# A change to a kernel

A Trainium2 kernel in raw Bass. Each change is traced through the code before it is run; then its result is given, and at the end why.

## The reference

~~~python
import numpy as np
import jax
import jax.numpy as jnp
def _softmax(x, axis=-1):
    return jax.nn.softmax(x, axis=axis)
def _gelu(x):
    return jax.nn.gelu(x, approximate=True)
def _silu(x):
    return jax.nn.silu(x)
def _sigmoid(x):
    return jax.nn.sigmoid(x)
def _layernorm(x, axis=-1, eps=1e-05):
    m = jnp.mean(x, axis=axis, keepdims=True)
    v = jnp.var(x, axis=axis, keepdims=True)
    return (x - m) / jnp.sqrt(v + eps)
def _scatter_add(tgt, idx, src, axis=0):
    return tgt.at[idx].add(src)
def _segment_sum(src, seg, n):
    return jax.ops.segment_sum(src, seg, n)
kernel_name = 'mk_adj_resnorm_d2_adj_r2_b5f724'
def setup_inputs(seed: int=0):
    np.random.seed(seed)
    _w = jnp.asarray
    def _rec_inputs():
        import jax
        import jax.numpy as jnp
        _gk = jax.random.key(seed)
        x = -0.0005207 + 1.001 * jax.random.normal(jax.random.fold_in(_gk, 1), (64, 128, 256), jnp.float32)
        _a = jax.random.bernoulli(jax.random.fold_in(_gk, 2), 0.0625, (64, 128, 128))
        adj = _a.astype(jnp.int32)
        return (x, adj)
    x, adj = _rec_inputs()
    def _L0_gnn_setup():
        import jax, jax.numpy as jnp
        import numpy as np
        NEG_INF = -1e+30
        NEG_SLOPE = 0.2
        key = jax.random.key(seed)
        k1, k2, k3, k4, k5 = jax.random.split(key, 5)
        B, N, D, H = (2, 1024, 256, 8)
        k = D // H
        return {'x': jax.random.normal(k1, (B, N, D), dtype=jnp.float32), 'A': jax.random.randint(k2, (B, N, N), 0, 2, dtype=jnp.int32), 'W_proj': jax.random.normal(k3, (D, D), dtype=jnp.float32) * (1.0 / np.sqrt(D)), 'W_att': jax.random.normal(k4, (H, 2 * k), dtype=jnp.float32) * (1.0 / np.sqrt(2 * k)), 'b_att': jax.random.normal(k5, (H,), dtype=jnp.float32) * 0.01}
    _L0_gnn_all = _L0_gnn_setup()
    _L0_gnn_in = {k: v for k, v in _L0_gnn_all.items() if k in ('W_proj', 'W_att', 'b_att')}
    del _L0_gnn_all
    def _L1_gnn_setup():
        import jax, jax.numpy as jnp
        import numpy as np
        L = 3
        D = 256
        B, N = (8, 512)
        EPS = 1e-05
        def layernorm(x, gamma, beta):
            mu = jnp.mean(x, axis=-1, keepdims=True)
            var = jnp.var(x, axis=-1, keepdims=True)
            return (x - mu) * jax.lax.rsqrt(var + EPS) * gamma + beta
        key = jax.random.key(seed)
        ks = jax.random.split(key, 12)
        s = 1.0 / np.sqrt(D)
        node_features = jax.random.normal(ks[0], (B, N, D), dtype=jnp.float32)
        adjacency_matrix = jax.random.randint(ks[1], (B, N, N), 0, 2, dtype=jnp.int32)
        return {'node_features': node_features, 'adjacency_matrix': adjacency_matrix, 'attn_w': jax.random.normal(ks[2], (L, 2 * D), dtype=jnp.float32) * (1.0 / np.sqrt(2 * D)), 'attn_b': jax.random.normal(ks[3], (L,), dtype=jnp.float32) * 0.01, 'W1': jax.random.normal(ks[4], (L, D, 4 * D), dtype=jnp.float32) * s, 'b1': jnp.zeros((L, 4 * D), dtype=jnp.float32), 'W2': jax.random.normal(ks[5], (L, 4 * D, D), dtype=jnp.float32) * (1.0 / np.sqrt(4 * D)), 'b2': jnp.zeros((L, D), dtype=jnp.float32), 'g1': jnp.ones((L, D), dtype=jnp.float32), 'beta1': jnp.zeros((L, D), dtype=jnp.float32), 'g2': jnp.ones((L, D), dtype=jnp.float32), 'beta2': jnp.zeros((L, D), dtype=jnp.float32)}
    _L1_gnn_all = _L1_gnn_setup()
    _L1_gnn_in = {k: v for k, v in _L1_gnn_all.items() if k in ('attn_w', 'attn_b', 'W1', 'b1', 'W2', 'b2', 'g1', 'beta1', 'g2', 'beta2')}
    del _L1_gnn_all
    return {'x': x, 'adj': adj, 'L0_gnn_W_proj': _L0_gnn_in['W_proj'], 'L0_gnn_W_att': _L0_gnn_in['W_att'], 'L0_gnn_b_att': _L0_gnn_in['b_att'], 'L1_gnn_attn_w': _L1_gnn_in['attn_w'], 'L1_gnn_attn_b': _L1_gnn_in['attn_b'], 'L1_gnn_W1': _L1_gnn_in['W1'], 'L1_gnn_b1': _L1_gnn_in['b1'], 'L1_gnn_W2': _L1_gnn_in['W2'], 'L1_gnn_b2': _L1_gnn_in['b2'], 'L1_gnn_g1': _L1_gnn_in['g1'], 'L1_gnn_beta1': _L1_gnn_in['beta1'], 'L1_gnn_g2': _L1_gnn_in['g2'], 'L1_gnn_beta2': _L1_gnn_in['beta2']}
def reference(x, adj, L0_gnn_W_proj, L0_gnn_W_att, L0_gnn_b_att, L1_gnn_attn_w, L1_gnn_attn_b, L1_gnn_W1, L1_gnn_b1, L1_gnn_W2, L1_gnn_b2, L1_gnn_g1, L1_gnn_beta1, L1_gnn_g2, L1_gnn_beta2):
    import jax
    import jax.numpy as jnp
    def _L0_gnn_ref(x, A, W_proj, W_att, b_att):
        import jax, jax.numpy as jnp
        import numpy as np
        NEG_INF = -1e+30
        NEG_SLOPE = 0.2
        B, N, _ = x.shape
        H, two_k = W_att.shape
        k = two_k // 2
        xp = jnp.einsum('bnd,do->bno', x, W_proj)
        xh = xp.reshape(B, N, H, k).transpose(0, 2, 1, 3)
        a_src = jnp.einsum('bhnk,hk->bhn', xh, W_att[:, :k])
        a_dst = jnp.einsum('bhnk,hk->bhn', xh, W_att[:, k:])
        scores = a_src[:, :, :, None] + a_dst[:, :, None, :] + b_att[None, :, None, None]
        scores = jax.nn.leaky_relu(scores, negative_slope=NEG_SLOPE)
        mask = (A > 0)[:, None, :, :]
        scores = jnp.where(mask, scores, NEG_INF)
        att = jax.nn.softmax(scores, axis=-1)
        out = jax.nn.relu(jnp.einsum('bhij,bhjk->bhik', att, xh))
        return out.transpose(0, 2, 1, 3).reshape(B, N, H * k)
    def _L1_gnn_ref(node_features, adjacency_matrix, attn_w, attn_b, W1, b1, W2, b2, g1, beta1, g2, beta2):
        import jax, jax.numpy as jnp
        import numpy as np
        L = 3
        D = 256
        B, N = (8, 512)
        EPS = 1e-05
        def layernorm(x, gamma, beta):
            mu = jnp.mean(x, axis=-1, keepdims=True)
            var = jnp.var(x, axis=-1, keepdims=True)
            return (x - mu) * jax.lax.rsqrt(var + EPS) * gamma + beta
        n = adjacency_matrix.shape[-1]
        mask = adjacency_matrix.astype(jnp.float32) + jnp.eye(n, dtype=jnp.float32) > 0
        x = node_features
        d = x.shape[-1]
        for l in range(attn_w.shape[0]):
            si = x @ attn_w[l, :d]
            sj = x @ attn_w[l, d:]
            scores = si[:, :, None] + sj[:, None, :] + attn_b[l]
            scores = jnp.where(scores >= 0, scores, 0.2 * scores)
            scores = jnp.where(mask, scores, -jnp.inf)
            attn = jax.nn.softmax(scores, axis=-1)
            agg = jnp.einsum('bij,bjd->bid', attn, x)
            h = layernorm(x + agg, g1[l], beta1[l])
            ff = jax.nn.gelu(h @ W1[l] + b1[l], approximate=False) @ W2[l] + b2[l]
            x = layernorm(h + ff, g2[l], beta2[l])
        return x
    x = _layernorm(x + _L0_gnn_ref(x, adj, L0_gnn_W_proj, L0_gnn_W_att, L0_gnn_b_att), axis=-1)
    x = _layernorm(x + _L1_gnn_ref(x, adj, L1_gnn_attn_w, L1_gnn_attn_b, L1_gnn_W1, L1_gnn_b1, L1_gnn_W2, L1_gnn_b2, L1_gnn_g1, L1_gnn_beta1, L1_gnn_g2, L1_gnn_beta2), axis=-1)
    return x
_drawn_inputs = setup_inputs
def setup_inputs(seed=0):
    import zlib
    import numpy as np
    out = dict(_drawn_inputs(seed))
    spreads = {'L1_gnn_b1': (0.0, 0.1),
     'L1_gnn_b2': (0.0, 0.1),
     'L1_gnn_g1': (1.0, 0.2),
     'L1_gnn_beta1': (0.0, 0.1),
     'L1_gnn_g2': (1.0, 0.2),
     'L1_gnn_beta2': (0.0, 0.1)}
    factors = {'L0_gnn_b_att': 53.979, 'L1_gnn_attn_b': 64.0}
    for name, (base, spread) in spreads.items():
        noise = np.random.default_rng([zlib.crc32(name.encode()), seed]).standard_normal(out[name].shape)
        drawn = base * np.exp(spread * noise) if base else spread * noise
        out[name] = jnp.asarray(drawn.astype(out[name].dtype))
    for name, factor in factors.items():
        out[name] = (out[name] * factor).astype(out[name].dtype)
    return out
~~~

## The kernel

This version passes the check below. Parts that the changes do not touch are left out, as marked.

~~~python
from contextlib import ExitStack
from itertools import cycle
import concourse.bass as bass
from concourse import mybir
F32 = mybir.dt.float32
F32R = mybir.dt.float32r
BF16 = mybir.dt.bfloat16
I32 = mybir.dt.int32
ALU = mybir.AluOpType
ACT = mybir.ActivationFunctionType
AX_X = mybir.AxisListType.X
EPS = 1e-5
SLOPE = 0.2
MASKED = -(2.0 ** 100)
def graph_network(nc, x, adj, w_proj, w_att, b_att, attn_w, attn_b, W1, b1, W2, b2,
                  g1, beta1, g2, beta2, out):
    B, N, D = x.shape
    H, K2 = w_att.shape
    KH = K2 // 2
    L = attn_w.shape[0]
    F = W1.shape[2]
    P = N
    G = 4
    S = 2
    TURNS = B // (G * S)
    KD = D // P
    FT = F // P
    NG = G * N
    assert P == 128 and NG == 512 and H * KH == D and KD == 2
    SLOTS = S * L
    HF = FT // 2
    R = 2
    assert (SLOTS * FT) % R == 0
    SPAN = 3 * FT
    X_AT = [g for g in range(G)]
    SCORE_AT = [5 + 4 * (h // 2) + h % 2 for h in range(H)]
    EXP_AT = [8 + 4 * p for p in range(H // 2)]
    TURN_AT = [11 + 4 * (h // 2) + h % 2 for h in range(H - 2)] + [21, 22]
    TAKE_AT = [TURN_AT[2 * p + 1] + 2 for p in range(H // 2)]
    bank_uses = sorted([(at, "x", g) for g, at in enumerate(X_AT)] +
                       [(at, "score", h) for h, at in enumerate(SCORE_AT)] +
                       [(at, "probs", h) for h, at in enumerate(TURN_AT)])
    USES = len(bank_uses)
    use_index = {(kind, i): j for j, (_, kind, i) in enumerate(bank_uses)}
    SD_AT, SCORES_AT, PROBS_AT, SUM_AT = 2, 3, 5, 6
    KEEP_AT = 5
    END_AT = 4
    with ExitStack() as ctx:
        def sb(name, shape, dt=F32):
            return ctx.enter_context(nc.sbuf_tensor(name, shape, dt))
        def sem(name):
            return ctx.enter_context(nc.semaphore(name))
        w1_hi, w1_lo = (sb(f"w1_{p}", [P, L, KD, F], F32R) for p in ("hi", "lo"))
        w2_hi, w2_lo = (sb(f"w2_{p}", [P, L, FT, D], F32R) for p in ("hi", "lo"))
        PW = D + 2 * H
# ... lines 56 to 61 left out
        NB, NK = L * FT, L * KD
# ... lines 63 to 71 left out
        MARKS = 16
# ... lines 73 to 76 left out
        x0 = sb("x0", [P, S, G, D])
        xs = sb("xs", [P, S, G, D])
        final = sb("final", [P, G, D])
# ... lines 80 to 91 left out
        sd = sb("sd", [P, 2 * G])
        rows1 = sb("rows1", [32 + 2 * G, P], F32R)
        top0 = sb("top0", [P, 4, G])
        top1 = sb("top1", [P, G])
        row_max0, row_max1, neg_max0, neg_max1 = (sb(k, [P, G]) for k in
                                                  ("row_max0", "row_max1", "neg_max0", "neg_max1"))
        sums0 = sb("sums0", [P, 2, G, 2])
        sums1 = sb("sums1", [P, G])
        recip0 = sb("recip0", [P, G, 2])
        recip1 = sb("recip1", [P, G])
        NORMS = ("l0", "n1", "n2", "end")
        stats = {k: sb(f"stats_{k}", [P, G, 6]) for k in NORMS}
        meanvar = {k: sb(f"meanvar_{k}", [P, G, 2]) for k in NORMS}
# ... lines 105 to 112 left out
        b2_b = xs[:, 0, 0:L, :]
        bank = [ctx.enter_context(nc.psum_tensor(f"bank{i}", [P, 512], F32)) for i in range(8)]
        U0, U1, V0, V1, Z, T, HB, HO = bank
        up_bank = [U0, U1]
        down_bank = [V0, V0, V1, V1]
        agg_bank = [Z, Z, T, T]
        HI_BY_ACT = 8
        def half(bank_, g):
            return bank_[:, (g % 2) * D:(g % 2) * D + D]
        s_rows = sem("rows_loaded")
        s_consts = sem("consts_loaded")
        s_batt = sem("head_bias_loaded")
        s_wp = sem("proj_loaded")
# ... lines 126 to 150 left out
        s_recip0 = sem("pair_recip")
# ... lines 152 to 164 left out
        s_pT_hi = sem("probsT_hi")
        s_pT_lo = sem("probsT_lo")
# ... lines 167 to 181 left out
        s_aff = sem("x_ready")
        s_sum = {k: sem(f"{k}_sum") for k in NORMS}
# ... lines 184 to 188 left out
        s_out = sem("out_stored")
        PER = {"l0": S, "n1": SLOTS, "n2": SLOTS, "end": S}
        block = ctx.enter_context(nc.Block())
        def f32(ap):
            return ap.bitcast(F32)
        def spread(ap, shape):
            return ap.broadcast_to(shape)
        def wait_after_start(engine, semaphore, value):
            if not (isinstance(value, int) and value <= 0):
                engine.wait_ge(semaphore, value)
        def vector_waits(dve, semaphore, value):
            dve.wait_ge(semaphore, value)
            dve.memset(dve_mark[:, next(dve_marks)], 0.0)
        def pool_waits(pool, semaphore, value):
# ... lines 203 to 213 left out
        def stage_flat(b):
            return stage[b % 2].rearrange("p a n -> p (a n)")
# ... lines 216 to 221 left out
        def _(sp):
# ... lines 223 to 242 left out
            def store(it, d, s):
                g0 = it * (S * G) + (d * S + s) * G
                sp.wait_ge(s_norm["end"], it * (S * G) + (d * S + s + 1) * G)
                sp.dma_start(out[bass.ds(g0, G), :, :].rearrange("g p d -> p g d"), final[:, :, :])\
                  .then_inc(s_out, 16)
            def load_next(it, d, s):
                if s == 0:
# ... lines 250 to 267 left out
            for d in (TURNS - 2, TURNS - 1):
                for s in range(S):
                    store(0, d, s)
            sp.wait_ge(s_out, 16 * S * TURNS)
        @block.gpsimd
        def _(pool):
# ... lines 274 to 293 left out
            def edges(t, s):
                wait_after_start(pool, s_h_w, t * (S * H) - (S - 1 - s) * H)
                pool_waits(pool, s_adj, t * (16 * S) + 16 * (s + 1))
                pool.tensor_scalar(edge0[:, s, :, :], adj_in[:, :, :], 0.0, MASKED, ALU.is_le, ALU.mult)\
                    .then_inc(s_edge0, 1)
            def self_edges(t, s):
                pool.wait_ge(s_edge0, t * S + s + 1)
                wait_after_start(pool, s_w, t * SLOTS - (S - 1 - s))
                pool.tensor_tensor(edge1[:, s, :, :], edge0[:, s, :, :],
                                   spread(off_diag[:, :].rearrange("p (o n) -> p o n", o=1), [P, G, N]),
                                   ALU.mult).then_inc(s_edge1, 1)
            def inverse_root(t, kind, n):
                pool.wait_ge(s_eps[kind], t * PER[kind] + n + 1)
                pool.tensor_tensor(rstd[kind][:, :], vareps[kind][:, :], half_neg[:, :], ALU.pow)\
                    .then_inc(s_rstd[kind], 1)
            def residual(t, n, g):
# ... lines 310 to 313 left out
                pool.wait_ge(s_res_step, t * (SLOTS * G) + n * G + g + 1)
                pool.tensor_tensor(xs[:, s, g, :], xs[:, s, g, :], shift1[:, l, :], ALU.add).then_inc(s_res, 1)
            def affine(t, n, g):
                l, s = n // S, n % S
# ... lines 318 to 324 left out
                pool.tensor_tensor(xs[:, s, g, :], xs[:, s, g, :], shift2[:, l, :], ALU.add)\
                    .then_inc(s_aff, 1)
            def slot(t, n, ff=True, before=True, after=True):
                pt, pn = (t, n - 1) if n else (t - 1, SLOTS - 1)
                if ff:
                    residual(t, n, 0)
                    if before:
                        inverse_root(pt, "n2", pn)
                    if n == 0:
                        inverse_root(t, "l0", 1)
                    if n == 3 and after:
                        inverse_root(t + 1, "l0", 0)
                    for g in range(1, G):
                        residual(t, n, g)
                    if before:
                        for g in range(G):
                            affine(pt, pn, g)
                        if pn >= SLOTS - S:
                            inverse_root(pt, "end", pn - (SLOTS - S))
                elif n == 3:
                    inverse_root(t + 1, "l0", 0)
                if after and n % 3 == 0:
                    edges(t + 1, n // 3)
                if after and n in (4, 5):
                    self_edges(t + 1, n - 4)
                if (ff and n + 1 < SLOTS) or (n + 1 == SLOTS and after):
                    mt, m = (t, n + 1) if n + 1 < SLOTS else (t + 1, 0)
                    inverse_root(mt, "n1", m)
            for n in range(SLOTS):
                slot(-1, n, ff=False, before=False)
            slot(0, 0, before=False)
            with pool.Fori(0, TURNS - 2) as it:
                for n in range(1, SLOTS):
# ... lines 358 to 368 left out
        def _(act):
# ... lines 370 to 398 left out
                act.activation(xh_hi[:, g, :], HO[:, 0:D], ACT.Copy).then_inc(s_xh_hi, 1)
            def head_exp(t, s, h):
                act.wait_ge(s_h_w, t * (S * H) + s * H + h + 1)
                for g in range(G):
                    c = slice(g * P, (g + 1) * P)
                    ins = act.activation(w0[:, h % 4, c], w0[:, h % 4, c], ACT.Exp, bias=top0[:, h % 4, g:g + 1],
                                         accum_out=sums0[:, h // 2 % 2, g, h % 2:h % 2 + 1])
                ins.then_inc(s_h_p, 1)
            def head_probsT_hi(t, s, h):
                act.wait_ge(s_hb, t * (S * USES) + s * USES + use_index["probs", h] + 1)
                act.activation(hT_hi[:, :], HB[:, :], ACT.Copy).then_inc(s_hT_hi, 1)
            def keep(t, s):
                act.wait_ge(s_xa_lo, t * SLOTS + s + 1)
                wait_after_start(act, s_sum["end"], t * (S * G) - (S - 1 - s) * G)
                act.activation(x0[:, s, :, :], xin[:, s, :, :], ACT.Copy).then_inc(s_kept, 1)
            def sdT_hi(t, m):
                act.wait_ge(s_sdT, t * SLOTS + m + 1)
                act.activation(rows1[0:2 * G, :], T[0:2 * G, 0:P], ACT.Copy).then_inc(s_sdT_hi, 1)
            def exponential(t, m):
                act.wait_ge(s_w, t * SLOTS + m + 1)
                for g in range(G):
                    c = slice(g * P, (g + 1) * P)
                    ins = act.activation(w1[:, c], w1[:, c], ACT.Exp, bias=top1[:, g:g + 1],
                                         accum_out=sums1[:, g:g + 1])
                ins.then_inc(s_p, 1)
            def probsT_hi(t, m):
                act.wait_ge(s_pT, t * SLOTS + m + 1)
                act.activation(nT_hi[:, 0, :], T[:, :], ACT.Copy).then_inc(s_pT_hi, 1)
# ... lines 427 to 430 left out
            def heads_step(t, s, step):
                for g in range(G):
                    if step == X_AT[g] + 1:
                        xT_hi(t, s, g)
                    if step == X_AT[g] + 2:
                        xh_parts(t, s, g)
                for h in range(H):
                    if step == TURN_AT[h] + 1:
                        head_probsT_hi(t, s, h)
                    if step == EXP_AT[h // 2]:
                        head_exp(t, s, h)
            def slot(t, n, ff=True, after=True):
                has_m = (ff and n + 1 < SLOTS) or (n + 1 == SLOTS and after)
                mt, m = (t, n + 1) if n + 1 < SLOTS else (t + 1, 0)
                for f in range(FT):
                    if ff:
                        e = n * FT + f
                        act.wait_ge(s_up, t * (SLOTS * FT) + e + 1)
                        b = bias1[:, (n // S) * FT + f:(n // S) * FT + f + 1]
                        wait_after_start(act, s_g_lo, t * (SLOTS * FT) + e - 1)
                        act.activation(g_full[:, f % 2, :], up_bank[f % 2][:, :], ACT.Gelu, bias=b)\
                           .then_inc(s_g, 1)
                        if f < HI_BY_ACT:
                            wait_after_start(act, s_down, t * (SLOTS * FT) + e - R + 1)
                            act.activation(G_hi[:, e % R, :], up_bank[f % 2][:, :], ACT.Gelu, bias=b)\
                               .then_inc(s_g_hi, 1)
                    if after:
                        heads_step(t + 1, n // 3, n % 3 * FT + f)
                    if has_m:
                        if f == SD_AT + 1:
                            sdT_hi(mt, m)
                        if f == PROBS_AT:
                            exponential(mt, m)
                        if f == PROBS_AT + 1:
                            probsT_hi(mt, m)
                    if f == KEEP_AT and n == 0 and ff:
                        keep(t, 1)
                    if f == KEEP_AT and n + 1 == SLOTS and after:
                        keep(t + 1, 0)
                if has_m:
                    nT_hi_parts(mt, m)
# ... lines 472 to 483 left out
        def _(pe):
# ... lines 485 to 527 left out
            def head_scores(t, s, h):
# ... lines 529 to 531 left out
                K = 32 + 2 * H
# ... lines 533 to 545 left out
            def head_sum(t, s, h):
                pe.wait_ge(s_hb_read, t * (S * USES) + s * USES + use_index["probs", h] + 1)
                pair = h // 2
                if pair and h % 2 == 0:
                    pe.wait_ge(s_taken, (t * S + s) * (H // 2) + pair)
                for g in range(G):
                    c = slice(g * P, (g + 1) * P)
# ... lines 553 to 556 left out
                mm.then_inc(s_head, 1)
            def heads_step(t, s, step):
                for g in range(G):
                    if step == X_AT[g] + 1:
                        project(t, s, g)
                for h in range(H):
                    if step == TURN_AT[h] + 1:
                        head_sum(t, s, h)
                for at, kind, i in bank_uses:
                    if step == at:
                        {"x": turn_x, "score": head_scores, "probs": turn_head}[kind](t, s, i)
            def turn_sd(t, m):
                pe.wait_ge(s_sd, t * (SLOTS * G) + (m + 1) * G)
                pe.transpose(T[0:2 * G, 0:P], sd[:, :], ident[:, :]).then_inc(s_sdT, 1)
            def scores(t, m):
                pe.wait_ge(s_sdT_lo, t * SLOTS + m + 1)
                K = 32 + 2 * G
                for g in range(G):
                    c = slice(g * P, (g + 1) * P)
                    pe.matmul(Z[:, c], spread(sel[0:K, G + g:G + g + 1], [K, P]), rows1[:, :], start=True, stop=False)
                    mm = pe.matmul(Z[:, c], rows1[:, :], spread(sel[0:K, g:g + 1], [K, P]), start=False, stop=True)
                mm.then_inc(s_z, 1)
            def turn_probs(t, m):
                pe.wait_ge(s_p, t * SLOTS + m + 1)
                for g in range(G):
                    c = slice(g * P, (g + 1) * P)
                    ins = pe.transpose(T[:, c], w1[:, c], ident[:, :])
                ins.then_inc(s_pT, 1)
            def aggregate(t, m, graphs):
                pe.wait_ge(s_xa_lo, t * SLOTS + m + 1)
                pe.wait_ge(s_pT_lo, t * SLOTS + m + 1)
                for g in graphs:
                    c = slice(g * P, (g + 1) * P)
                    split_matmul(half(agg_bank[g], g), nT_hi[:, 0, c], nT_lo[:, 0, c],
                                 xa_hi[:, g, :], xa_lo[:, g, :], True, True).then_inc(s_agg, 1)
            def turn_norm(t, m):
                for k in range(KD):
                    for g in range(G):
                        if k == 0:
                            pe.wait_ge(s_norm["n1"], t * (SLOTS * G) + m * G + g + 1)
                        ins = pe.transpose([Z, T][k][:, g * P:(g + 1) * P],
                                           xs[:, m % S, g, k * P:(k + 1) * P], ident[:, :])
                    ins.then_inc(s_nT, 1)
            def up(t, n, f):
                l = n // S
                e = n * FT + f
                c = slice(f * P, (f + 1) * P)
                if f == 0:
                    pe.wait_ge(s_nT_lo, t * (SLOTS * KD) + n * KD + 1)
                wait_after_start(pe, s_g_hi, t * (SLOTS * FT) + e - 1)
                for k in range(KD):
                    if f == 0 and k == KD - 1:
                        pe.wait_ge(s_nT_lo, t * (SLOTS * KD) + (n + 1) * KD)
                    mm = split_matmul(up_bank[f % 2][:, :], w1_hi[:, l, k, c], w1_lo[:, l, k, c],
                                      nT_hi[:, k, :], nT_lo[:, k, :], k == 0, k == KD - 1)
                mm.then_inc(s_up, 1)
            def down(t, n, f):
                l = n // S
                e = n * FT + f
                if f == 0:
                    wait_after_start(pe, s_sum["n2"], t * (SLOTS * G) + n * G)
                pe.wait_ge(s_g_lo, t * (SLOTS * FT) + e + 1)
                for g in range(G):
                    c = slice(g * P, (g + 1) * P)
                    mm = split_matmul(half(down_bank[g], g), G_hi[:, e % R, c], G_lo[:, e % R, c],
                                      w2_hi[:, l, f, :], w2_lo[:, l, f, :], f == 0 and g % 2 == 0, f == FT - 1 and g % 2 == 1)
                mm.then_inc(s_down, 1)
            def slot(t, n, ff=True, after=True):
                has_m = (ff and n + 1 < SLOTS) or (n + 1 == SLOTS and after)
                mt, m = (t, n + 1) if n + 1 < SLOTS else (t + 1, 0)
                if ff:
                    up(t, n, 0)
                    up(t, n, 1)
                for f in range(FT):
                    if ff:
                        if f + 2 < FT:
                            up(t, n, f + 2)
                        down(t, n, f)
                    if after:
                        heads_step(t + 1, n // 3, n % 3 * FT + f)
                    if has_m:
                        if f == SD_AT:
                            turn_sd(mt, m)
                        if f == SCORES_AT:
                            scores(mt, m)
                        if f == PROBS_AT:
                            turn_probs(mt, m)
                        if f == SUM_AT:
                            aggregate(mt, m, range(0, 2))
                        if f == SUM_AT + 1:
                            aggregate(mt, m, range(2, G))
                if has_m:
                    turn_norm(mt, m)
            for n in range(SLOTS):
                slot(-1, n, ff=False)
            slot(0, 0)
            with pe.Fori(0, TURNS - 2) as it:
                for n in range(1, SLOTS):
# ... lines 655 to 661 left out
        def _(dve):
# ... lines 663 to 724 left out
            def head_exponents(t, s, h):
# ... lines 726 to 736 left out
                dve.wait_ge(s_h_max, count)
                dve.tensor_scalar(neg_max0[:, :], row_max0[:, :], -1.0, None, ALU.mult).then_inc(s_h_neg, 1)
                dve.wait_ge(s_h_neg, count)
                dve.scalar_tensor_tensor(top0[:, h % 4, :], neg_max0[:, :], SLOPE, neg_max0[:, :],
                                         ALU.mult, ALU.min).then_inc(s_hb_read, 1)
                dve.scalar_tensor_tensor(w, w, SLOPE, w, ALU.mult, ALU.max).then_inc(s_h_w, 1)
            def head_probsT_lo(t, s, h):
                dve.wait_ge(s_hT_hi, t * (S * H) + s * H + h + 1)
                low_part(hT_lo[:, :], HB[:, :], hT_hi[:, :]).then_inc(s_hb_read, 1)
            def take_pair(t, s, pair):
                count = (t * S + s) * (H // 2) + pair + 1
                dve.wait_ge(s_head, t * (S * H) + s * H + 2 * pair + 2)
                dve.reciprocal(recip0[:, :, :], sums0[:, pair % 2, :, :]).then_inc(s_recip0, 1)
                dve.wait_ge(s_recip0, count)
                o = (pair % 2) * D
                sums = HO[:, o:o + D]
                dve.tensor_tensor(sums.rearrange("p (x c) -> p x c", c=KH), sums.rearrange("p (x c) -> p x c", c=KH),
                                  spread(recip0[:, :, :].rearrange("p g (i o) -> p (g i) o", o=1), [P, 2 * G, KH]),
                                  ALU.mult).then_inc(s_scaled, 1)
                dve.wait_ge(s_scaled, count)
                c = slice(2 * pair * KH, 2 * (pair + 1) * KH)
                dve.scalar_tensor_tensor(xin[:, s, :, c], sums.rearrange("p (g c) -> p g c", g=G), 0.0,
                                         xin[:, s, :, c], ALU.max, ALU.add).then_inc(s_taken, 1)
            def row_stats(t, kind, n, g, rows, done, count):
                dve.wait_ge(done, count)
                dve.bn_stats(stats[kind][:, g, :], rows).then_inc(s_stat[kind], 1)
            def mean_var(t, kind, n):
                for g in range(G):
                    if g == 0:
                        vector_waits(dve, s_stat[kind], t * (PER[kind] * G) + (n + 1) * G)
                    ins = dve.bn_aggr(meanvar[kind][:, g, :], stats[kind][:, g, :])
                ins.then_inc(s_var[kind], 1)
                dve.wait_ge(s_var[kind], t * PER[kind] + n + 1)
                dve.tensor_scalar(vareps[kind][:, :], meanvar[kind][:, :, 1], EPS, None, ALU.add)\
                   .then_inc(s_eps[kind], 1)
            def normalize(t, kind, n, g, rows):
                if g == 0:
                    dve.wait_ge(s_rstd[kind], t * PER[kind] + n + 1)
                dve.tensor_scalar(rows, rows, meanvar[kind][:, g, 0:1], rstd[kind][:, g:g + 1],
                                  ALU.subtract, ALU.mult).then_inc(s_norm[kind], 1)
            def heads_stats(t, s):
                for g in range(G):
                    row_stats(t, "l0", s, g, xin[:, s, g, :], s_taken, (t * S + s + 1) * (H // 2))
                mean_var(t, "l0", s)
            def heads_norm(t, s):
                for g in range(G):
                    normalize(t, "l0", s, g, xin[:, s, g, :])
            def heads_step(t, s, step):
                for pair in range(H // 2):
                    if step == TAKE_AT[pair]:
                        take_pair(t, s, pair)
                for g in range(G):
                    if step == X_AT[g] + 2:
                        xh_parts(t, s, g)
                for at, kind, i in bank_uses:
                    if step == at + 1:
                        {"x": xT_lo, "score": head_exponents, "probs": head_probsT_lo}[kind](t, s, i)
            def gelu_parts(t, n, f):
                e = n * FT + f
                count = t * (SLOTS * FT) + e + 1
                if f >= HI_BY_ACT:
                    dve.wait_ge(s_g, count)
                    wait_after_start(dve, s_down, count - R)
                    dve.tensor_copy(G_hi[:, e % R, :], g_full[:, f % 2, :]).then_inc(s_g_hi, 1)
                dve.wait_ge(s_g_hi, count)
                low_part(G_lo[:, e % R, :], g_full[:, f % 2, :], G_hi[:, e % R, :]).then_inc(s_g_lo, 1)
            def src_dst(t, m, g):
                l, s = m // S, m % S
                rows = (xin if l == 0 else xs)[:, s, g, :]
                if l == 0:
                    dve.wait_ge(s_norm["l0"], t * (S * G) + s * G + g + 1)
                else:
                    dve.wait_ge(s_norm["n2"], t * (SLOTS * G) + (m - S) * G + g + 1)
                if g:
                    dve.wait_ge(s_sd, t * (SLOTS * G) + m * G + g)
                dve.tensor_tensor_reduce(out=w1[:, 0:D], in0=rows, in1=attw[:, l, 0:D], scale=1.0,
                                         scalar=attb[:, l:l + 1], op0=ALU.mult, op1=ALU.add,
                                         accum_out=sd[:, g:g + 1])
                dve.tensor_tensor_reduce(out=w1[:, D:2 * D], in0=rows, in1=attw[:, l, D:2 * D], scale=1.0,
                                         scalar=0.0, op0=ALU.mult, op1=ALU.add,
                                         accum_out=sd[:, G + g:G + g + 1]).then_inc(s_sd, 1)
            def sdT_lo(t, m):
                dve.wait_ge(s_sdT_hi, t * SLOTS + m + 1)
                low_part(rows1[32:32 + 2 * G, :], T[0:2 * G, 0:P], rows1[0:2 * G, :]).then_inc(s_sdT_lo, 1)
            def xa_parts(t, m):
                l, s = m // S, m % S
                src = (xin if l == 0 else xs)[:, s, :, :]
                if l == 0:
                    dve.wait_ge(s_norm["l0"], t * (S * G) + (s + 1) * G)
                else:
                    dve.wait_ge(s_aff, t * (SLOTS * G) + (m - S + 1) * G)
                wait_after_start(dve, s_agg, t * (SLOTS * G) + m * G)
                dve.tensor_copy(xa_hi[:, :, :], src).then_inc(s_xa_hi, 1)
                dve.wait_ge(s_xa_hi, t * SLOTS + m + 1)
                low_part(xa_lo[:, :, :], src, xa_hi[:, :, :]).then_inc(s_xa_lo, 1)
            def exponents(t, m):
                count = t * SLOTS + m + 1
                if m < S:
                    vector_waits(dve, s_edge1, t * S + m + 1)
                vector_waits(dve, s_z, count)
                for g in range(G):
                    c = slice(g * P, (g + 1) * P)
                    ins = dve.tensor_tensor_reduce(out=w1[:, c], in0=Z[:, c], in1=edge1[:, m % S, g, :], scale=1.0,
                                                   scalar=-3.0e38, op0=ALU.add, op1=ALU.max,
                                                   accum_out=row_max1[:, g:g + 1])
                ins.then_inc(s_max, 1)
                dve.wait_ge(s_max, count)
                dve.tensor_scalar(neg_max1[:, :], row_max1[:, :], -1.0, None, ALU.mult).then_inc(s_neg, 1)
                dve.wait_ge(s_neg, count)
                dve.scalar_tensor_tensor(top1[:, :], neg_max1[:, :], SLOPE, neg_max1[:, :], ALU.mult, ALU.min)
                dve.scalar_tensor_tensor(w1[:, :], w1[:, :], SLOPE, w1[:, :], ALU.mult, ALU.max).then_inc(s_w, 1)
            def probsT_lo(t, m):
                dve.wait_ge(s_pT_hi, t * SLOTS + m + 1)
                low_part(nT_lo[:, 0, :], T[:, :], nT_hi[:, 0, :]).then_inc(s_pT_lo, 1)
            def attention_sums(t, m, graphs):
                l, s = m // S, m % S
                if 0 in graphs:
                    if l == 0:
                        dve.wait_ge(s_kept, t * S + m + 1)
                    dve.wait_ge(s_p, t * SLOTS + m + 1)
                    dve.reciprocal(recip1[:, :], sums1[:, :]).then_inc(s_recip, 1)
                    dve.wait_ge(s_recip, t * SLOTS + m + 1)
                dve.wait_ge(s_agg, t * (SLOTS * G) + m * G + graphs[-1] + 1)
                for g in graphs:
                    dve.scalar_tensor_tensor(xs[:, s, g, :], half(agg_bank[g], g), recip1[:, g:g + 1],
                                             (x0 if l == 0 else xs)[:, s, g, :], ALU.mult, ALU.add)\
                       .then_inc(s_sum["n1"], 1)
                for g in graphs:
                    row_stats(t, "n1", m, g, xs[:, s, g, :], s_sum["n1"], t * (SLOTS * G) + m * G + g + 1)
# ... lines 866 to 868 left out
            def nT_lo_parts(t, m):
                for k in range(KD):
                    dve.wait_ge(s_nT_hi, t * (SLOTS * KD) + m * KD + k + 1)
                    low_part(nT_lo[:, k, :], [Z, T][k][:, :], nT_hi[:, k, :]).then_inc(s_nT_lo, 1)
            def feed_forward_sum(t, n, g):
                s = n % S
                dve.wait_ge(s_down, t * (SLOTS * FT) + (n + 1) * FT)
                dve.wait_ge(s_res, t * (SLOTS * G) + n * G + g + 1)
                dve.tensor_tensor(xs[:, s, g, :], half(down_bank[g], g), xs[:, s, g, :], ALU.add)\
                   .then_inc(s_sum["n2"], 1)
            def feed_forward_stats(t, n):
                for g in range(G):
                    row_stats(t, "n2", n, g, xs[:, n % S, g, :], s_sum["n2"], t * (SLOTS * G) + n * G + g + 1)
                mean_var(t, "n2", n)
            def feed_forward_norm(t, n):
                for g in range(G):
                    normalize(t, "n2", n, g, xs[:, n % S, g, :])
            def end_sum(t, s):
                wait_after_start(dve, s_out, t * (16 * S) + 16 * s)
                for g in range(G):
                    dve.wait_ge(s_aff, t * (SLOTS * G) + (SLOTS - S + s) * G + g + 1)
                    dve.tensor_tensor(final[:, g, :], xs[:, s, g, :], x0[:, s, g, :], ALU.add)\
                       .then_inc(s_sum["end"], 1)
                for g in range(G):
                    row_stats(t, "end", s, g, final[:, g, :], s_sum["end"], t * (S * G) + s * G + g + 1)
                mean_var(t, "end", s)
            def end_norm(t, s):
                for g in range(G):
                    normalize(t, "end", s, g, final[:, g, :])
            def slot(t, n, ff=True, before=True, after=True):
                has_m = (ff and n + 1 < SLOTS) or (n + 1 == SLOTS and after)
                mt, m = (t, n + 1) if n + 1 < SLOTS else (t + 1, 0)
                pt, pn = (t, n - 1) if n else (t - 1, SLOTS - 1)
                ends = ff and before and pn >= SLOTS - S
                if n == 0:
                    ht, hs, has_heads = t, 1, ff
                else:
                    ht, hs, has_heads = t + 1, 0, n == 3 and after
                for f in range(FT):
                    if ff:
                        gelu_parts(t, n, f)
                    if f == 0:
                        if ff and before:
                            feed_forward_norm(pt, pn)
                        if has_heads:
                            heads_step(ht, hs, SPAN)
                            heads_stats(ht, hs)
                    if f == 1 and has_heads:
                        heads_norm(ht, hs)
                    if has_m and f in (SD_AT - 1, SD_AT):
                        for g in range(2 * (f - SD_AT + 1), 2 * (f - SD_AT + 2)):
                            src_dst(mt, m, g)
                    if has_m:
                        if f == SD_AT + 1:
                            sdT_lo(mt, m)
                        if f == SCORES_AT + 1:
                            exponents(mt, m)
                            xa_parts(mt, m)
                        if f == PROBS_AT + 1:
                            probsT_lo(mt, m)
                        if f == SUM_AT + 1:
                            attention_sums(mt, m, range(0, 2))
                    if after:
                        heads_step(t + 1, n // 3, n % 3 * FT + f)
                    if ends and f == END_AT:
                        end_sum(pt, pn - (SLOTS - S))
                    if ends and f == END_AT + 2:
                        end_norm(pt, pn - (SLOTS - S))
                if has_m:
                    attention_sums(mt, m, range(2, G))
                    mean_var(mt, "n1", m)
                if ff:
                    for g in range(0, 2):
                        feed_forward_sum(t, n, g)
                if has_m:
                    attention_norm(mt, m)
                if ff:
                    for g in range(2, G):
                        feed_forward_sum(t, n, g)
                if has_m:
                    nT_lo_parts(mt, m)
                if ff:
                    feed_forward_stats(t, n)
            for n in range(SLOTS):
                slot(-1, n, ff=False, before=False)
            slot(0, 0, before=False)
            with dve.Fori(0, TURNS - 2) as it:
                for n in range(1, SLOTS):
                    slot(it, n)
                slot(it + 1, 0)
            for n in range(1, SLOTS):
                slot(TURNS - 2, n)
            for n in range(SLOTS):
                slot(TURNS - 1, n, after=False)
            feed_forward_norm(TURNS - 1, SLOTS - 1)
            end_sum(TURNS - 1, S - 1)
            end_norm(TURNS - 1, S - 1)
_INS = ['x', 'adj', 'L0_gnn_W_proj', 'L0_gnn_W_att', 'L0_gnn_b_att', 'L1_gnn_attn_w', 'L1_gnn_attn_b',
        'L1_gnn_W1', 'L1_gnn_b1', 'L1_gnn_W2', 'L1_gnn_b2', 'L1_gnn_g1', 'L1_gnn_beta1', 'L1_gnn_g2',
        'L1_gnn_beta2']
_OUTS = [((64, 128, 256), 'float32')]
def kernel(**inputs):
# ... lines 971 to 976 left out
    for name in _INS:
        a = _np.ascontiguousarray(inputs[name])
        arrays[f"in_{name}_dram"] = a
        args.append(nc.dram_tensor(f"in_{name}_dram", a.shape, _mybir.dt.from_np(a.dtype),
                                   kind="ExternalInput").ap())
    for i, (shape, dtype) in enumerate(_OUTS):
        dt = _mybir.dt.from_np(_np.dtype(dtype))
        args.append(nc.dram_tensor(f"out_{i}_dram", shape, dt, kind="ExternalOutput").ap())
# ... lines 985 to 988 left out
~~~

## The check

Each version is built for the chip and then run in the instruction-level simulator with its race detector on. The run must end, and the outputs must be finite and agree with the reference within bounds. A version can fail by a data race, a semaphore race, a deadlock, NaN or inf, wrong values, a read of memory that it has not written, or a refusal by the build. The simulator fills memory that was never written with NaN and refuses most reads of bytes that still belong to an earlier tile.

## Change 1, to the kernel above

~~~diff
--- before.py
+++ after.py
@@ -31,20 +31,22 @@
     HF = FT // 2
     R = 2
     assert (SLOTS * FT) % R == 0
+    SD_AT, PROBS_AT, SUM_AT = 2, 5, 6
+    KEEP_AT = 5
+    END_AT = 4
     SPAN = 3 * FT
     X_AT = [g for g in range(G)]
-    SCORE_AT = [5 + 4 * (h // 2) + h % 2 for h in range(H)]
-    EXP_AT = [8 + 4 * p for p in range(H // 2)]
-    TURN_AT = [11 + 4 * (h // 2) + h % 2 for h in range(H - 2)] + [21, 22]
+    SCORE_AT = [5, 8, 9, 10, 11, 17, 18, 19]
+    EXP_AT = [7] + 4 * [FT + PROBS_AT] + 3 * [2 * FT + PROBS_AT]
+    TURN_AT = [7, 13, 14, 15, 16, 21, 22, 23]
     TAKE_AT = [TURN_AT[2 * p + 1] + 2 for p in range(H // 2)]
     bank_uses = sorted([(at, "x", g) for g, at in enumerate(X_AT)] +
                        [(at, "score", h) for h, at in enumerate(SCORE_AT)] +
                        [(at, "probs", h) for h, at in enumerate(TURN_AT)])
     USES = len(bank_uses)
+    LATE = 2
+    assert max(TAKE_AT) < SPAN + LATE and H == 8
     use_index = {(kind, i): j for j, (_, kind, i) in enumerate(bank_uses)}
-    SD_AT, SCORES_AT, PROBS_AT, SUM_AT = 2, 3, 5, 6
-    KEEP_AT = 5
-    END_AT = 4
     with ExitStack() as ctx:
         def sb(name, shape, dt=F32):
             return ctx.enter_context(nc.sbuf_tensor(name, shape, dt))
@@ -116,7 +118,7 @@
         up_bank = [U0, U1]
         down_bank = [V0, V0, V1, V1]
         agg_bank = [Z, Z, T, T]
-        HI_BY_ACT = 8
+        HI_BY_ACT = 0
         def half(bank_, g):
             return bank_[:, (g % 2) * D:(g % 2) * D + D]
         s_rows = sem("rows_loaded")
@@ -193,6 +195,12 @@
             return ap.bitcast(F32)
         def spread(ap, shape):
             return ap.broadcast_to(shape)
+        def late_stream(t, n, ff, after):
+            if n == 0 and ff:
+                return t, S - 1
+            if n == 3 and after:
+                return t + 1, 0
+            return None
         def wait_after_start(engine, semaphore, value):
             if not (isinstance(value, int) and value <= 0):
                 engine.wait_ge(semaphore, value)
@@ -437,11 +445,10 @@
                 for h in range(H):
                     if step == TURN_AT[h] + 1:
                         head_probsT_hi(t, s, h)
-                    if step == EXP_AT[h // 2]:
-                        head_exp(t, s, h)
             def slot(t, n, ff=True, after=True):
                 has_m = (ff and n + 1 < SLOTS) or (n + 1 == SLOTS and after)
                 mt, m = (t, n + 1) if n + 1 < SLOTS else (t + 1, 0)
+                late, sd_at = late_stream(t, n, ff, after), SD_AT + (n == 0)
                 for f in range(FT):
                     if ff:
                         e = n * FT + f
@@ -454,15 +461,21 @@
                             wait_after_start(act, s_down, t * (SLOTS * FT) + e - R + 1)
                             act.activation(G_hi[:, e % R, :], up_bank[f % 2][:, :], ACT.Gelu, bias=b)\
                                .then_inc(s_g_hi, 1)
+                    if has_m and f == sd_at + 1:
+                        sdT_hi(mt, m)
+                    if has_m and f == PROBS_AT:
+                        exponential(mt, m)
+                    batch = [h for h in range(H) if EXP_AT[h] == n % 3 * FT + f and after]
+                    for h in batch[:1]:
+                        head_exp(t + 1, n // 3, h)
+                    if has_m and f == PROBS_AT:
+                        probsT_hi(mt, m)
+                    for h in batch[1:]:
+                        head_exp(t + 1, n // 3, h)
+                    if f < LATE and late:
+                        heads_step(*late, SPAN + f)
                     if after:
                         heads_step(t + 1, n // 3, n % 3 * FT + f)
-                    if has_m:
-                        if f == SD_AT + 1:
-                            sdT_hi(mt, m)
-                        if f == PROBS_AT:
-                            exponential(mt, m)
-                        if f == PROBS_AT + 1:
-                            probsT_hi(mt, m)
                     if f == KEEP_AT and n == 0 and ff:
                         keep(t, 1)
                     if f == KEEP_AT and n + 1 == SLOTS and after:
@@ -624,6 +637,7 @@
             def slot(t, n, ff=True, after=True):
                 has_m = (ff and n + 1 < SLOTS) or (n + 1 == SLOTS and after)
                 mt, m = (t, n + 1) if n + 1 < SLOTS else (t + 1, 0)
+                late, sd_at = late_stream(t, n, ff, after), SD_AT + (n == 0)
                 if ff:
                     up(t, n, 0)
                     up(t, n, 1)
@@ -632,12 +646,10 @@
                         if f + 2 < FT:
                             up(t, n, f + 2)
                         down(t, n, f)
-                    if after:
-                        heads_step(t + 1, n // 3, n % 3 * FT + f)
                     if has_m:
-                        if f == SD_AT:
+                        if f == sd_at:
                             turn_sd(mt, m)
-                        if f == SCORES_AT:
+                        if f == sd_at + 1:
                             scores(mt, m)
                         if f == PROBS_AT:
                             turn_probs(mt, m)
@@ -645,6 +657,10 @@
                             aggregate(mt, m, range(0, 2))
                         if f == SUM_AT + 1:
                             aggregate(mt, m, range(2, G))
+                    if f < LATE and late:
+                        heads_step(*late, SPAN + f)
+                    if after:
+                        heads_step(t + 1, n // 3, n % 3 * FT + f)
                 if has_m:
                     turn_norm(mt, m)
             for n in range(SLOTS):
@@ -900,32 +916,29 @@
                 mt, m = (t, n + 1) if n + 1 < SLOTS else (t + 1, 0)
                 pt, pn = (t, n - 1) if n else (t - 1, SLOTS - 1)
                 ends = ff and before and pn >= SLOTS - S
-                if n == 0:
-                    ht, hs, has_heads = t, 1, ff
-                else:
-                    ht, hs, has_heads = t + 1, 0, n == 3 and after
+                late, sd_at = late_stream(t, n, ff, after), SD_AT + (n == 0)
                 for f in range(FT):
+                    if has_m and f == PROBS_AT + 1:
+                        probsT_lo(mt, m)
                     if ff:
                         gelu_parts(t, n, f)
-                    if f == 0:
-                        if ff and before:
-                            feed_forward_norm(pt, pn)
-                        if has_heads:
-                            heads_step(ht, hs, SPAN)
-                            heads_stats(ht, hs)
-                    if f == 1 and has_heads:
-                        heads_norm(ht, hs)
-                    if has_m and f in (SD_AT - 1, SD_AT):
-                        for g in range(2 * (f - SD_AT + 1), 2 * (f - SD_AT + 2)):
-                            src_dst(mt, m, g)
+                    if f == 0 and ff and before:
+                        feed_forward_norm(pt, pn)
+                    if f < LATE and late:
+                        heads_step(*late, SPAN + f)
+                        if f == LATE - 1:
+                            heads_stats(*late)
+                    if f == LATE and late:
+                        heads_norm(*late)
                     if has_m:
-                        if f == SD_AT + 1:
+                        if f in (sd_at - 1, sd_at):
+                            for g in range(2 * (f - sd_at + 1), 2 * (f - sd_at + 2)):
+                                src_dst(mt, m, g)
+                        if f == sd_at + 1:
                             sdT_lo(mt, m)
-                        if f == SCORES_AT + 1:
+                        if f == sd_at + 2:
                             exponents(mt, m)
                             xa_parts(mt, m)
-                        if f == PROBS_AT + 1:
-                            probsT_lo(mt, m)
                         if f == SUM_AT + 1:
                             attention_sums(mt, m, range(0, 2))
                     if after:
~~~

### Trace

1. The hunks, in order.
- Constants: `SD_AT, PROBS_AT, SUM_AT`, `KEEP_AT` and `END_AT` move up and `SCORES_AT` goes. `SCORE_AT`, `EXP_AT` (now per head) and `TURN_AT` get new steps. `LATE = 2` and an assert are added. They touch HB use order, `w0`, `top0`, `sums0`, HO.
- `HI_BY_ACT = 0`: every `G_hi` part now comes from the vector engine (`s_g_hi`, `s_g`).
- `late_stream`: names the stream whose steps 24 and 25 run in slots 0 and 3.
- Scalar: `head_exp` leaves `heads_step` and is batched around `exponential` and `probsT_hi`; late steps are added.
- Tensor: `sd_at`, `scores` at `sd_at + 1`, heads after attention, late steps (HB, HO, T, Z).
- Vector: late steps, `heads_stats` at f=1, `heads_norm` at f=2, `probsT_lo` ahead of `gelu_parts`, `sd_at` shifts.

2. Does the new table keep HB uses in one order on every engine? With H=8, uses sort as x0..x3 (0-3), score0 5, probs0 7, scores 1-4 at 8-11, probs 1-4 at 13-16, scores 5-7 at 17-19, probs 5-7 at 21-23. No two share a step and USES is 20. The vector engine reads at `at + 1` and increments `s_hb_read` once per use in the same order. `TAKE_AT` is 15, 17, 23, 25, and 25 < 26 meets the assert. Closed by the sort. The waits inside `turn_x`, `turn_head` and `head_scores` are left out.

3. Are the four `w0` slots safe, now that five heads stand between score 0 and probs 1? Head 4 goes to `w0[:, 0]` at vector step 12. Head 0 was transposed out of that slot at tensor step 7, and score 4 is issued on the tensor engine at step 11, after it. Head 5 (`w0[:, 1]`, vector step 18) follows probs1 at 13; heads 6 and 7 follow 14 and 15. Matmuls complete in program order, so the increment behind score 5 also covers the transposes of probs 1. `top0[:, h % 4]` follows the same turns, its exponentials being ahead of the transposes. Closed.

4. Do the two `sums0` slots survive the same stretch? `sums0` stays `[P, 2, G, 2]`, and `head_exp` still has `accum_out=sums0[:, h // 2 % 2, g, h % 2:h % 2 + 1]`.
- Head 0 writes `sums0[:, 0, g, 0]` at step 7.
- Heads 1, 2, 3, 4 run in the batch at step 13. They write (0,1), (1,0), (1,1) and, for head 4, 4 // 2 % 2 = 0 and 4 % 2 = 0: (0,0) again.
- Pair 0 is read by `dve.reciprocal(recip0[:, :, :], sums0[:, pair % 2, :, :])` at `TAKE_AT[0]` = 15.
Head 4 therefore reuses head 0's cells two steps before their reader.

5. Does a wait hold head 4's exponential until that reciprocal? Its only printed wait is `act.wait_ge(s_h_w, t * (S * H) + s * H + h + 1)`, value 5 for the first stream. Vector step 12 raises that, ahead of `take_pair` at step 15. In the earlier table, score 4 was at 13, so vector step 14 ran `take_pair(0)` (14) first and `head_exponents(4)` after it. That order supplied the protection, and it is gone.

6. Can the reciprocal still win by timing? `take_pair(0)` waits for `s_head` 2, which `head_sum(1)` raises at tensor step 14. That sum needs head 1's transposed parts, and `head_probsT_lo` waits for `s_hT_hi` of head 1. The scalar engine runs `head_probsT_hi(t, s, 1)` at step 14, after the whole batch of step 13, head 4 included. The Trainium skill's PSUM page gives ScalarE a strict FIFO queue. So the overwrite precedes the read on every schedule. The two are ordered through `s_hT_hi`, so this is not an unordered access but the wrong content.

7. What follows from it? `recip0[:, g, 0]` for pair 0 is the reciprocal of head 4's denominator, while HO holds head 0's unnormalised sum. `xin[:, s, :, 0:32]` gets head 0 scaled by denominator0⁻¹ replaced with denominator4⁻¹. The denominators sum exponentials relative to each row's own maximum over about eight neighbours, with differing scores per head, so they differ by sizeable factors. They stay positive and finite, so NaN is not expected. This happens for every row of every graph.

8. Are the other pairs hit? Head 5 exponentiates at 21 into (0,1); its `s_h_w` comes at vector step 18, after take 0 at 15. Heads 6 and 7 write slot 1 after vector steps 19 and 20, after take 1 at 17. Pair 2 reads head 4 and head 5 at 23. The next stream's head 0 writes (0,0) at step 7, long after take 2, and its `head_exponents` at vector step 6 follows. Only head 0 of each stream is wrong.

9. Does the HO rotation or the late work deadlock? `head_sum(2)` at 15 needs take 0, whose own need is `head_sum(1)` at 14. `head_sum(4)` at 17 needs take 1, fed at 16. `head_sum(6)` at 23 needs take 2, fed by `head_sum(5)` at 22. `head_sum(7)` is at 24, take 3 at 25; f=1 runs it before the new stream's steps. `project` shares HO with take 3, and its wait is left out, so that bank order cannot be judged here.

10. Does `HI_BY_ACT = 0` starve a semaphore? `f >= HI_BY_ACT` now always holds, so the vector engine waits for `s_g`, then for `s_down` at `count - R`, and increments `s_g_hi` once per e. For e=0 that is 1, and `up` of e=2 waits for 1. For e=47 the copy raises 48, matching the wait before `low_part`. There is a single incrementing engine. Closed.

11. Do the shifted attention steps meet? For n=0, `sd_at` is 3: `heads_norm` at f=2 precedes `src_dst` at f=2 and 3, `turn_sd` is at 3, `scores` at 4, `exponents` and `exponential` at 5, `turn_probs` at 5. Vector f=5 needs only `gelu` 5, already issued on the scalar engine. `probsT_lo` at f=6 waits for scalar f=5, whose transposes follow `down` of f=5. `keep(t, 1)` at f=5 waits for `xa_parts` of f=5. The root for l0 needs `s_eps` from f=1, which no later step blocks. No cycle in the printed lines.

12. Forecast: the certain fault is head 4's accumulator landing in head 0's `sums0` cells before the pair is taken. It yields finite, wrong normalisation in an eighth of the first layer's features, carried through to the output. A conflict on HO remains possible only through unseen lines, and ranks below. The build and the run should complete and the comparison should fail.

Verdict before the run: it gives wrong values (chance of passing: 4 in 100).

### Result

The version gave wrong values.

~~~text
output 0 (64, 128, 256): relative error 4.660e-02 (under 2e-2 is asked for); farthest at (0, 75, 29): 2.0475831031799316 for 0.02549612708389759
~~~

## Trying a fix

Step 4 found this fault: head 4 overwrites head 0's cell in `sums0[:, 0]` before `take_pair(0)` reads it. That wrong scale on head 0 accounts for finite output at relative error 4.660e-02, with 2.0475831031799316 for 0.02549612708389759 at (0, 75, 29).

~~~diff
--- before.py
+++ after.py
@@ -98,5 +98,5 @@
         row_max0, row_max1, neg_max0, neg_max1 = (sb(k, [P, G]) for k in
                                                   ("row_max0", "row_max1", "neg_max0", "neg_max1"))
-        sums0 = sb("sums0", [P, 2, G, 2])
+        sums0 = sb("sums0", [P, 3, G, 2])
         sums1 = sb("sums1", [P, G])
         recip0 = sb("recip0", [P, G, 2])
@@ -411,5 +411,5 @@
                     c = slice(g * P, (g + 1) * P)
                     ins = act.activation(w0[:, h % 4, c], w0[:, h % 4, c], ACT.Exp, bias=top0[:, h % 4, g:g + 1],
-                                         accum_out=sums0[:, h // 2 % 2, g, h % 2:h % 2 + 1])
+                                         accum_out=sums0[:, h // 2 % 3, g, h % 2:h % 2 + 1])
                 ins.then_inc(s_h_p, 1)
             def head_probsT_hi(t, s, h):
@@ -763,5 +763,5 @@
                 count = (t * S + s) * (H // 2) + pair + 1
                 dve.wait_ge(s_head, t * (S * H) + s * H + 2 * pair + 2)
-                dve.reciprocal(recip0[:, :, :], sums0[:, pair % 2, :, :]).then_inc(s_recip0, 1)
+                dve.reciprocal(recip0[:, :, :], sums0[:, pair % 3, :, :]).then_inc(s_recip0, 1)
                 dve.wait_ge(s_recip0, count)
                 o = (pair % 2) * D
~~~

Three slots keep pairs 0, 1 and 2 apart. Pair 3 reuses slot 0, but head 6 waits for `s_h_w` from vector step 19, after take 0 at 15; the next stream's head 0 waits for vector step 6, after take 3. The tile grows by 32 bytes per partition, which a full SBUF could refuse. A second fault in unprinted bank waits, such as `project` against take 3 on HO, remains possible but seems less likely than a pass. Chance of passing: 85 in 100.

The patched version passed the check.

The run confirms that a third `sums0` slot suffices and that the larger tile fits; the forecast's risk on HO did not show. It does not say which waits guard HO in the left-out lines, and the patched version was not run on a chip. The patch cures the fault and gives up 32 bytes per partition. A wait for `s_taken` before head 4's exponential would deadlock, since head 1's `head_probsT_hi` stands behind it.

## Why change 1 failed

The rule is the code's: a slot may be rewritten only after its reader. In the passing kernel `head_exponents` of head 4 stood at vector step 14, after `take_pair(0)` in that step, and head 4's exponential waits for the `s_h_w` that it raises. A chip would likewise compute wrong values from the failing version, since the Trainium skill's PSUM page gives ScalarE a strict FIFO queue.

The trace in hindsight. Steps 4 to 6 decided it. Step 8 limited the damage to head 0, and the reported column, one of head 0's columns 0 to 31, agrees with it.

Step 3 is false in "five heads stand between score 0 and probs 1": the scores between steps 5 and 13 are those of heads 1 to 4, which is four. Its conclusion on the `w0` slots is unaffected. Step 11's "Vector f=5 needs only `gelu` 5" holds only of the scalar engine's work up to `exponents`: for n=0, `exponents` in that step also waits for `s_edge1` and for `s_z`, which the tensor engine's `scores` at f=4 raises, so no cycle follows from it.

The patched version passed with the same step tables, so neither step 9's doubt about HO nor a cycle of the kind step 11 looked for showed in the check. Step 9 left the wait in `project` unjudged because its lines are left out; steps 2 and 3 also touch partly left-out functions.

To carry over. When a schedule change moves producers or readers against each other, list every buffer that is written by a rotating index, accumulator outputs included, and recheck that each slot's reader still comes before its next writer.
